# A change to a kernel

A Trainium2 kernel in raw Bass. Each change is traced through the code before it is run; then its result is given, and at the end why.

## The inputs

From the reference program:

~~~python
kernel_name = 'mk_lm_tower_d4_tok_ids768_r4_a88902'
~~~

The reference program's inputs, by name, type and shape:

~~~text
x: int32 [16, 128]
L0_tok_token_emb_table: float32 [119547, 192]
L0_tok_token_type_emb_table: float32 [2, 192]
L0_tok_full_position_emb_table: float32 [128, 192]
L0_attn_Wq: float32 [192, 192]
L0_attn_bq: float32 [192]
L0_attn_Wk: float32 [192, 192]
L0_attn_bk: float32 [192]
L0_attn_Wv: float32 [192, 192]
L0_attn_bv: float32 [192]
L0_ffn_router_w: float32 [16, 192]
L0_ffn_w1: float32 [192, 3072]
L0_ffn_w2: float32 [3072, 192]
L1_attn_norm_w: float32 [192]
L1_attn_norm_b: float32 [192]
L1_attn_in_w: float32 [768, 192]
L1_attn_conv_w: float32 [384, 4]
L1_attn_conv_b: float32 [384]
L1_attn_xproj_w: float32 [44, 384]
L1_attn_dt_w: float32 [384, 12]
L1_attn_dt_b: float32 [384]
L1_attn_A_log: float32 [384, 16]
L1_attn_D: float32 [384]
L1_attn_out_w: float32 [192, 384]
L1_ffn_Wr: float32 [8, 192]
L1_ffn_W1: float32 [8, 768, 192]
L1_ffn_b1: float32 [8, 768]
L1_ffn_W2: float32 [8, 192, 768]
L1_ffn_b2: float32 [8, 192]
L1_ffn_sW1: float32 [768, 192]
L1_ffn_sb1: float32 [768]
L1_ffn_sW2: float32 [192, 768]
L1_ffn_sb2: float32 [192]
L2_attn_w_qkv: float32 [576, 192]
L2_attn_b_qkv: float32 [576]
L2_attn_w_proj: float32 [192, 192]
L2_attn_b_proj: float32 [192]
L2_ffn_P: float32 [8, 192, 16]
L2_ffn_C: float32 [8, 64, 16]
L2_ffn_W1: float32 [8, 64, 16, 32]
L2_ffn_b1: float32 [8, 64, 32]
L2_ffn_W2: float32 [8, 64, 32, 16]
L2_ffn_b2: float32 [8, 64, 16]
L2_ffn_G1: float32 [128, 64]
L2_ffn_g1b: float32 [64]
L2_ffn_G2: float32 [64, 192]
L2_ffn_g2b: float32 [192]
L3_attn_w_qkv: float32 [192, 2304]
L3_attn_scale: float32 [12]
L3_attn_w_out: float32 [768, 192]
L3_attn_b_out: float32 [192]
L3_ffn_switch_w: float32 [192, 8]
L3_ffn_switch_b: float32 [8]
L3_ffn_w1: float32 [8, 192, 768]
L3_ffn_b1: float32 [8, 768]
L3_ffn_w2: float32 [8, 768, 192]
L3_ffn_b2: float32 [8, 192]
~~~

## The kernel

This version passes the check below. Parts that the changes do not touch are left out, as marked.

~~~python
from contextlib import ExitStack
import concourse.bass as bass
from concourse import mybir
F32 = mybir.dt.float32
BF16 = mybir.dt.bfloat16
I32 = mybir.dt.int32
U32 = mybir.dt.uint32
U8 = mybir.dt.uint8
I16 = mybir.dt.int16
BF16_ONE = 0x3F80
ALU = mybir.AluOpType
ACT = mybir.ActivationFunctionType
AX = mybir.AxisListType
P = 128
NB = 16
D = 192
DC = 96
NG = 4
GS = NB // NG
GT = GS * P
T = NB * P
# ... lines 22 to 28 left out
    def round(self, i, per_round, before=0):
# ... lines 30 to 32 left out
    def end_round(self, before=0):
# ... lines 34 to 37 left out
    def step(self, ins):
        self.n += 1
        ins.then_inc(self.sem, 1)
        self.eng.wait_ge(self.sem, self.base + self.n)
class Stage:
# ... lines 43 to 52 left out
    def sb(self, name, shape, dt=F32):
        return self.ctx.enter_context(self.nc.sbuf_tensor(f"{self.name}_{name}", shape, dt))
    def psum(self, name, shape, dt=F32):
        return self.ctx.enter_context(self.nc.psum_tensor(f"{self.name}_{name}", shape, dt))
# ... lines 57 to 61 left out
def along(ap, axis, shape):
    return ap.unsqueeze(axis).to_broadcast(shape)
def embed_stage(nc, m, a):
    with Stage(nc, "emb") as s:
# ... lines 66 to 71 left out
        earlier = s.sb("earlier", [P, P])
# ... lines 73 to 79 left out
        counts = s.psum("counts", [P, 512])
        q_ps = [s.psum(f"q_ps{i}", [P, NW], BF16) for i in range(2)]
        row_ps = s.psum("row_ps", [P, 2, 512])
# ... lines 83 to 90 left out
        def _(sp):
# ... lines 92 to 96 left out
            sp.dma_start(m.ident[:], a["ident"]).then_inc(consts_in, 16)
# ... lines 98 to 127 left out
        def _(act):
            act.wait_ge(consts_in, 80)
            act.wait_ge(q_scaled, 1)
            for k in range(WC):
                nc.scalar.activation(q_diag[:, k, :], m.ident[0:DC, 0:DC], ACT.Copy, scale=q_scale[:, k:k + 1])\
                    .then_inc(q_diags, 1)
            act.wait_ge(q_turns, 1)
            for c in range(2):
                last = nc.scalar.activation(q_turned[:, c, :], q_ps[c][0:DC, :], ACT.Copy)
            last.then_inc(q_kept, 1)
            act.wait_ge(q_rows, 1)
            nc.scalar.activation(q_row[:].rearrange("p (n t) -> p n t", n=2), row_ps[:, :, 0:4 * DC], ACT.Copy)\
                .then_inc(q_kept, 1)
            act.wait_ge(seg_split, 1)
            for b in range(NB):
                last = nc.scalar.activation(second[:, b, :], types[:, 1, :], ACT.Copy, scale=seg_is[:, 1, b:b + 1])
            last.then_inc(second_ready, 1)
        @block.vector
        def _(v):
# ... lines 147 to 151 left out
            c.step(nc.vector.tensor_reduce(q_max[:], q_w[:], AX.X, ALU.max, apply_absolute_value=True))
# ... lines 153 to 155 left out
            c.step(nc.vector.tensor_tensor(q_w[:], q_w[:], along(q_inv[:], 2, full), ALU.mult))
            v.wait_ge(consts_in, 80)
            c.step(nc.vector.tensor_copy(m.bf_ident[:], m.ident[:]))
# ... lines 159 to 189 left out
        c.step(nc.vector.scalar_tensor_tensor(p, p, 1.0 / inverse, x, ALU.add, ALU.mult))
    c.step(nc.vector.tensor_scalar(bits, n, float(1 << 23), float(127 << 23), ALU.mult, ALU.add))
    c.step(nc.vector.scalar_tensor_tensor(x, p, 1.0, bits.bitcast(F32), ALU.add, ALU.mult))
def norm_stage(nc, m, a, name, src=None, router=None, n_routes=0, affine=None, add_src=False, ahead=(), gate=None,
               wide=None, tail=None):
    src = m.h if src is None else src
    HB, RING = NB // 2, 3
    with Stage(nc, name) as s:
        stats = s.sb("stats", [P, NB, 6])
        mean, apart, shifted = (s.sb(n, [P, NB]) for n in ("mean", "apart", "shifted"))
        var = s.sb("var", [P, NB])
# ... lines 201 to 214 stand in the diff
            gate.tiles(s, HB)
        block = s.block()
        def half(k):
            return slice(k * HB, (k + 1) * HB)
        @block.sync
        def _(sp):
            if router is not None:
                sp.dma_start(wr[:], a[router]).then_inc(w_in, 16)
            if affine is not None:
                sp.dma_start(gain[:], a[affine[0]]).then_inc(w_in, 16)
                sp.dma_start(shift[:], a[affine[1]]).then_inc(w_in, 16)
            if gate is not None and gate.bias:
# ... lines 227 to 230 left out
        def _(v):
            c = Chain(v, dve)
            def spread(k):
# ... lines 234 to 240 left out
                c.step(nc.vector.tensor_tensor(apart[:, at], even, odd, ALU.subtract))
# ... lines 242 to 246 left out
                v.sem_inc(var_ready, 1)
                c.step(nc.vector.tensor_scalar(mean[:, at], mean[:, at], 0.5, None, ALU.mult))
            def scales(k):
                at = half(k)
                v.wait_ge(std_ready, k + 1)
                c.step(nc.vector.reciprocal(rstd[:, at], std[:, at]))
                if affine is None:
                    newton_steps(nc, c, rstd[:, at], var[:, at], std[:, at])
                c.step(nc.vector.scalar_tensor_tensor(shifted[:, at], mean[:, at], -1.0, rstd[:, at], ALU.mult, ALU.mult))
                v.sem_inc(scaled, 1)
            def rows(g):
# ... lines 258 to 261 left out
                if affine is not None:
                    x = m.xn[:, at]
                    c.step(last)
                    v.wait_ge(act_rows, g + 1)
                    c.step(nc.vector.tensor_tensor(x, x, along(gain[:], 1, [P, GS, D]), ALU.mult))
                    last = nc.vector.tensor_tensor(x, x, along(shift[:], 1, [P, GS, D]), ALU.add)
                last.then_inc(rows_ready, 1)
            for k in range(2):
                spread(k)
            for k in range(2):
                scales(k)
                if affine is not None and k == 0:
# ... lines 274 to 276 left out
            if gate is not None:
# ... lines 278 to 280 left out
                for k in range(2):
                    v.wait_ge(logits_kept, (k + 1) * NG // 2)
                    gate.steps(nc, c, m, half(k))
            if tail is not None:
                tail(v)
        @block.tensor
        def _(pe):
            def turn(g):
                pe.wait_ge(rows_ready, g + 1)
                pe.wait_ge(act_rows, g + 1)
                if g >= RING:
                    pe.wait_ge(cols_ready, g - RING + 1)
                for t in range(g * GS, (g + 1) * GS):
                    at, x = slice(t % GS * P, (t % GS + 1) * P), m.xn[:, t, :]
                    bank = turned[g % RING]
                    if wide is None:
                        for c in range(2):
                            last = nc.tensor.transpose(bank[0:DC, c, at], x[:, c * DC:(c + 1) * DC], m.ident[:])
                    else:
# ... lines 300 to 331 stand in the diff
                nc.scalar.activation(std[:, half(k)], var[:, half(k)], ACT.Sqrt).then_inc(std_ready, 1)
            def keep_cols(g):
                act.wait_ge(turned_ready, g + 1)
                if wide is None:
                    nc.scalar.activation(m.xt[:, :, g * GT:(g + 1) * GT], turned[g % RING][0:DC], ACT.Copy)\
                        .then_inc(cols_ready, 1)
                else:
                    cols = slice(g * GT, (g + 1) * GT)
                    nc.scalar.activation(wide[:, 0, cols], turned[g % RING][:, 0], ACT.Copy)
                    for row in (0, D - P):
                        last = nc.scalar.activation(wide[row:row + D - P, 1, cols], turned[g % RING][0:D - P, 1],
                                                    ACT.Copy)
                    last.then_inc(cols_ready, 1)
            def rows(g):
                act.wait_ge(scaled, g * GS // HB + 1)
                for t in range(g * GS + GS // 2, (g + 1) * GS):
                    last = nc.scalar.activation(m.xn[:, t, :], src[:, t, :], ACT.Identity, bias=shifted[:, t:t + 1],
                                                scale=rstd[:, t:t + 1])
                last.then_inc(act_rows, 1)
            for k in range(2):
                root(k)
            rows(0)
            for g in range(NG):
                if g + 1 < NG:
# ... lines 356 to 363 stand in the diff
    with Stage(nc, name) as s:
        stats = s.sb("stats", [P, NB, 6])
        mean, apart, shifted, var, std, rstd, plain, second, std2, rstd2 = (
            s.sb(n, [P, NB]) for n in "mean apart shifted var std rstd plain second std2 rstd2".split())
        y = s.sb("y", [P, NB, D])
        gain = s.sb("gain", [P, D])
        shift = s.sb("shift", [P, D])
        turned = [s.psum(f"turned{i}", [P, 2, 512]) for i in range(RING)]
        names = "w_in dve var_ready std_ready scaled second_ready std2_ready y_rows act_rows rows_ready turned_ready cols_ready"
        (w_in, dve, var_ready, std_ready, scaled, second_ready, std2_ready, y_rows, act_rows, rows_ready, turned_ready,
         cols_ready) = (s.sem(n) for n in names.split())
# ... lines 375 to 386 left out
        def _(pool):
            for g in range(NG):
                pool.wait_ge(y_rows, g + 1)
                pool.wait_ge(act_rows, g + 1)
                nc.gpsimd.tensor_tensor(m.h[:, group(g)], m.h[:, group(g)], y[:, group(g)], ALU.add)
        @block.vector
        def _(v):
            c = Chain(v, dve)
            def spread(k):
# ... lines 396 to 400 left out
                c.step(nc.vector.tensor_tensor(apart[:, at], even, odd, ALU.subtract))
# ... lines 402 to 407 left out
                v.sem_inc(var_ready, 1)
                c.step(nc.vector.tensor_scalar(mean[:, at], mean[:, at], 0.5, None, ALU.mult))
            def first_scales(k):
                at = half(k)
                v.wait_ge(std_ready, k + 1)
# ... lines 413 to 415 left out
                v.sem_inc(scaled, 1)
# ... lines 417 to 425 left out
            def second_rows(g):
                v.wait_ge(y_rows, g + 1)
                v.wait_ge(act_rows, g + 1)
# ... lines 429 to 433 left out
                nc.vector.tensor_tensor(x, x, along(shift[:], 1, [P, GS, D]), ALU.add).then_inc(rows_ready, 1)
# ... lines 435 to 449 left out
        def _(pe):
            for g in range(NG):
                pe.wait_ge(rows_ready, g + 1)
                if g >= RING:
                    pe.wait_ge(cols_ready, g - RING + 1)
                for t in range(g * GS, (g + 1) * GS):
                    at, x = slice(t % GS * P, (t % GS + 1) * P), m.xn[:, t, :]
                    for c in range(2):
                        last = nc.tensor.transpose(turned[g % RING][0:DC, c, at], x[:, c * DC:(c + 1) * DC], m.ident[:])
                last.then_inc(turned_ready, 1)
        @block.scalar
        def _(act):
            def rows(g):
                act.wait_ge(scaled, g * GS // HB + 1)
# ... lines 464 to 466 left out
                last.then_inc(act_rows, 1)
            for k in range(2):
                act.wait_ge(var_ready, k + 1)
                nc.scalar.activation(std[:, half(k)], var[:, half(k)], ACT.Sqrt).then_inc(std_ready, 1)
# ... lines 471 to 476 left out
            for g in range(NG):
                act.wait_ge(turned_ready, g + 1)
                nc.scalar.activation(m.xt[:, :, g * GT:(g + 1) * GT], turned[g % RING][0:DC], ACT.Copy)\
                    .then_inc(cols_ready, 1)
class Gate:
# ... lines 482 to 484 left out
    def tiles(self, s, n):
# ... lines 486 to 488 left out
        self.e, self.rank, self.whole, self.part = (s.sb(x, [P, n, E]) for x in ("e", "rank", "whole", "part"))
# ... lines 490 to 492 left out
    def rank_steps(self, nc, c, vals):
# ... lines 494 to 502 left out
        c.step(nc.vector.tensor_reduce(self.rank[:], self.work[:], AX.X, ALU.add))
    def steps(self, nc, c, m, at):
        E, full = self.E, [P, self.n, self.E]
        lg, share, top_v, e, rank = m.logits[:, at, 0:E], m.gate[:, at, 0:E], self.top_v, self.e, self.rank
        if self.bias:
            c.step(nc.vector.tensor_tensor(lg, lg, along(self.bias_sb[:], 1, full), ALU.add))
        c.step(nc.vector.tensor_reduce(top_v[:], lg, AX.X, ALU.max))
        c.step(nc.vector.tensor_tensor(e[:], lg, along(top_v[:], 2, full), ALU.subtract))
        if not self.soft_first:
            self.rank_steps(nc, c, lg)
        exp_steps(nc, c, *(t[:].rearrange("p t e -> p (t e)") for t in (e, self.whole, self.part, self.bits)))
        if self.soft_first:
            c.step(nc.vector.tensor_reduce(top_v[:], e[:], AX.X, ALU.add))
            c.step(nc.vector.reciprocal(top_v[:], top_v[:]))
            c.step(nc.vector.tensor_tensor(e[:], e[:], along(top_v[:], 2, full), ALU.mult))
# ... lines 518 to 522 left out
        if self.keep_probs:
            c.step(nc.vector.tensor_reduce(m.prob_max[:, at], e[:], AX.X, ALU.max))
            c.step(nc.vector.tensor_copy(m.chosen[:, at], rank[:]))
        else:
            c.step(nc.vector.tensor_reduce(top_v[:], share, AX.X, ALU.add))
            c.step(nc.vector.reciprocal(top_v[:], top_v[:]))
            c.step(nc.vector.tensor_tensor(share, share, along(top_v[:], 2, full), ALU.mult))
class Loads:
    pass
def experts_stage(nc, m, a, name, tiles, func, w1_sb, w2_sb, w_in, wide, gate):
# ... lines 533 to 536 left out
    REST = D - P
    with Stage(nc, name) as s:
        ht = [s.sb(f"ht{i}", [P, GT]) for i in range(NHT)]
        up = [s.psum(f"up{i}", [P, 512]) for i in range(NUP)]
        dn = [s.psum(f"dn{i}", [P, GS, 256]) for i in range(2)]
# ... lines 542 to 553 left out
        def _(pe):
            def up_products(g, p):
                cols = slice(g * GT, (g + 1) * GT)
                for f in (2 * p, 2 * p + 1):
# ... lines 558 to 560 left out
                    nc.tensor.matmul(up[k % NUP][:], w1_sb[:, 0, f, :], wide[:, 0, cols], start=True, stop=False)
                for f in (2 * p, 2 * p + 1):
                    rows = slice(REST * (f % 2), REST * (f % 2 + 1))
                    nc.tensor.matmul(up[(g * NT + f) % NUP][:], w1_sb[rows, 1, f, :], wide[rows, 1, cols],
# ... lines 565 to 894 left out
def retention_stage(nc, m, w, scratch):
    ends = [sum(RET_GROUPS[:i + 1]) - 1 for i in range(len(RET_GROUPS))]
    with Stage(nc, "ret") as s:
        wq, wk, wkv, bq, bk, bkv, decay, mean_w, w_in = (w.wq, w.wk, w.wkv, w.bq, w.bk, w.bkv, w.decay, w.mean_w,
                                                          w.w_in)
# ... lines 900 to 930 left out
        def _(pe):
# ... lines 932 to 981 left out
            def variances(i):
# ... lines 983 to 985 left out
                nc.tensor.matmul(o_ps[:, 432:432 + n], mean_w[:], rsq[:].rearrange("p b h -> p (b h)")[:, 0:n],
                                 start=True, stop=True).then_inc(var_ready, 1)
# ... lines 988 to 1005 left out
        def _(act):
# ... lines 1007 to 1015 left out
            def roots(i):
                act.wait_ge(eps_added, i + 1)
                n = RET_GROUPS[i]
                nc.scalar.activation(std[:, 0:n], var[:, 0:n], ACT.Sqrt).then_inc(std_ready, 1)
            def keep_turned(b):
                act.wait_ge(ot_ready, b + 1)
                act.wait_ge(o_ready, b)
                nc.scalar.activation(turned_o[:], sc[:, 0:HG, HG * P:], ACT.Copy).then_inc(ot_kept, 1)
# ... lines 1024 to 1033 left out
        def _(v):
# ... lines 1035 to 1054 left out
            def sums(i):
                n = RET_GROUPS[i]
                v.wait_ge(o_added, ends[i] + 1)
                nc.vector.tensor_reduce(rs[:, 0:n], o[:, batches(i)], AX.X, ALU.add).then_inc(rs_ready, 1)
            def centre(i):
                n = RET_GROUPS[i]
                heads = [P, n, H0, HD0]
                x, part = o[:, batches(i)], sq[:, 0:n]
# ... lines 1063 to 1068 left out
                nc.vector.tensor_reduce(rsq[:, 0:n], part, AX.X, ALU.add).then_inc(rsq_ready, 1)
            def scaled(i):
                n = RET_GROUPS[i]
                heads = [P, n, H0, HD0]
                x = o[:, batches(i)]
                spread = o_ps[:, 432:432 + n * H0].rearrange("p (b h) -> p b h", h=H0)
                v.wait_ge(var_ready, i + 1)
                nc.vector.tensor_scalar(var[:, 0:n], spread, LN_EPS, None, ALU.add).then_inc(eps_added, 1)
                v.wait_ge(std_ready, i + 1)
                c.step(nc.vector.reciprocal(inv[:, 0:n], std[:, 0:n]))
                newton_steps(nc, c, inv[:, 0:n], var[:, 0:n], std[:, 0:n])
                nc.vector.tensor_tensor(x, x, along(inv[:, 0:n], 3, heads), ALU.mult).then_inc(normed, 1)
# ... lines 1081 to 1112 left out
def switch_stage(nc, m, a):
    with Stage(nc, "sw") as s:
# ... lines 1115 to 1124 left out
        wide = s.sb("wide", [P, NB * D])
# ... lines 1126 to 1146 left out
        REST = D - P
# ... lines 1148 to 1198 left out
        def _(pe):
            nc.tensor.transpose(col_ps[0:NB, 0:P], m.prob_max[:], m.ident[:]).then_inc(turned, 1)
# ... lines 1201 to 1221 left out
            def up_products(e):
                pe.wait_ge(kept_x, e + 1)
                for p in range(F7 // 2):
# ... lines 1225 to 1230 left out
                    for k in pair:
                        part = slice(REST * (k % 2), REST * (k % 2 + 1))
# ... lines 1233 to 1254 left out
        def _(act):
            act.wait_ge(turned, 1)
            nc.scalar.activation(p_col[:], col_ps[0:NB, 0:P], ACT.Copy).then_inc(copied, 1)
# ... lines 1258 to 1267 left out
        def _(v):
# ... lines 1269 to 1323 left out
            def keep_o(e):
# ... lines 1325 to 1327 left out
                nc.vector.tensor_tensor(o[e % 2][:], dn[0:SLOT_P, 0:SLOT_T, 0:D],
                                        along(b2[0:SLOT_P, e, :], 1, [SLOT_P, SLOT_T, D]), ALU.add).then_inc(o_ready, 1)
# ... lines 1330 to 1369 left out
    def step(self, ins):
        self.need(self.mark(ins))
# ... lines 1372 to 1388 left out
def split_w1(nc, v, w, h):
    x, part = w.w1[:, h], [p[:, h] for p in w.w1_part]
    base = 3 * h
    v.wait_ge(w.w1_in[h], 16)
    nc.vector.tensor_copy(part[0], x).then_inc(w.split_own, 1)
    v.wait_ge(w.split_own, base + 1)
    nc.vector.tensor_tensor(x, x, part[0], ALU.subtract).then_inc(w.split_own, 1)
    v.wait_ge(w.split_own, base + 2)
    nc.vector.tensor_copy(part[1], x).then_inc(w.split_own, 1)
    v.wait_ge(w.split_own, base + 3)
    nc.vector.tensor_tensor(part[2], x, part[1], ALU.subtract).then_inc(w.w1_split, 1)
def codes_stage(nc, m, a, w):
    with Stage(nc, "cod") as s:
# ... lines 1402 to 1452 left out
        def _(sp):
# ... lines 1454 to 1466 left out
            def bring_gates(g, k):
# ... lines 1468 to 1470 left out
                sp.dma_start(wide_gates[:, step % GRING].rearrange("p j t -> p (j t)"),
                             along(m.gate_scratch[g % 2, k // HT, k % HT].rearrange("e j t -> e (j t)"), 0,
                                   [SH, ET, QD * GT])).then_inc(gates_in[step % GRING], 16)
# ... lines 1474 to 1487 left out
        def _(pe):
# ... lines 1489 to 1561 left out
            def down(step):
# ... lines 1563 to 1637 left out
        def _(act):
# ... lines 1639 to 1641 left out
            def keep_first(n, dst, src):
                act.wait_ge(first_ready, n + 1)
                nc.scalar.activation(dst, src(first_bank[n % len(first_bank)]), ACT.Copy).then_inc(first_kept, 1)
# ... lines 1645 to 1652 left out
            def high_z(g):
                nc.scalar.activation(z_part[0][:], z, ACT.Copy).then_inc(z_high, 1)
            def mid_z(g):
                act.wait_ge(z_rest_ready, g + 1)
                nc.scalar.activation(z_part[1][:], z_rest, ACT.Copy).then_inc(z_mid, 1)
# ... lines 1658 to 1660 left out
            def high_w(g, t):
                act.wait_ge(weighted, GS * g + t + 1)
                nc.scalar.activation(part_of(0, t), by_block(t), ACT.Copy).then_inc(w_high, 1)
            def mid_w(g, t):
                act.wait_ge(w_rest, GS * g + t + 1)
                nc.scalar.activation(part_of(1, t), by_block(t), ACT.Copy).then_inc(w_mid, 1)
            def keep_comb(n):
# ... lines 1668 to 1670 left out
                nc.scalar.activation(comb_t[:, n % 2, :], comb[:], ACT.Copy).then_inc(comb_kept, 1)
# ... lines 1672 to 1745 left out
        def _(v):
# ... lines 1747 to 1749 left out
            def rest_z(g):
# ... lines 1751 to 1753 left out
                nc.vector.tensor_tensor(z_rest, z, z_part[0][:], ALU.subtract).then_inc(z_rest_ready, 1)
            def low_z(g):
                v.wait_ge(z_mid, g + 1)
                nc.vector.tensor_tensor(z_part[2][:], z_rest, z_part[1][:], ALU.subtract).then_inc(z_low, 1)
# ... lines 1758 to 1761 left out
            def shift(g, t):
# ... lines 1763 to 1765 left out
                nc.vector.tensor_tensor(ex[:, cols, :], lg[:, cols, :], along(best[:, cols, 0], 2, full),
                                        ALU.subtract).then_inc(shifted, 1)
# ... lines 1768 to 1789 left out
            def rest_w(g, t):
                v.wait_ge(w_high, GS * g + t + 1)
                nc.vector.tensor_tensor(by_block(t), by_block(t), part_of(0, t), ALU.subtract).then_inc(w_rest, 1)
            def low_w(g, t):
                v.wait_ge(w_mid, GS * g + t + 1)
                nc.vector.tensor_tensor(part_of(2, t), by_block(t), part_of(1, t), ALU.subtract).then_inc(w_low, 1)
# ... lines 1796 to 1806 left out
            def add_out(g, i):
                n = tail_turn(g) + 1 + i
                v.wait_ge(misc_ready, n + 1)
                at = m.h[:, g * GS + 2 * i:g * GS + 2 * i + 2, :].rearrange("p t d -> p (t d)")
                nc.vector.tensor_tensor(at, at, misc[:, 0:2 * D], ALU.add).then_inc(misc_kept, 1)
# ... lines 1812 to 1834 left out
            nc.vector.tensor_tensor(b2_part[2][:], b2, b2_part[1][:], ALU.subtract).then_inc(b2_ready, 1)
# ... lines 1836 to 1913 left out
def mamba_stage(nc, m, w):
    NIT = ROUNDS_M * DS
    with Stage(nc, "mam") as s:
        in_w, conv_w, conv_b, xproj, dt_w, dt_b = w.in_w, w.conv_w, w.conv_b, w.xproj, w.dt_w, w.dt_b
        decay, skip, out_w, pick, w_in = w.decay, w.skip, w.out_w, w.pick, w.w_in
# ... lines 1919 to 2135 left out
        def _(act):
            def keep_pre(c, bank, ready, kept, n):
                act.wait_ge(ready, n + 1)
                nc.scalar.activation(u_pre[:, c, :, PAD:PAD + P], by_seq(bank), ACT.Copy).then_inc(kept, 1)
# ... lines 2140 to 2142 left out
            def keep_dbl(r, bank, ready, kept, n):
                act.wait_ge(ready, n + 1)
                nc.scalar.activation(dbl[:], bank, ACT.Copy).then_inc(dbl_kept, 1)
                nc.scalar.activation(c_part[r % 2][:], bank[0:CP, :], ACT.Copy).then_inc(kept, 1)
# ... lines 2147 to 2150 left out
            def mid_c(r):
                act.wait_ge(c_rest_ready, r + 1)
                rows = slice(C_ROWS[2], CP)
                nc.scalar.activation(c_mid[rows, :], c_rest[rows, :], ACT.Copy)
                rows = slice(C_ROWS[1], C_ROWS[2])
                nc.scalar.activation(c_part[r % 2][rows, :], c_rest[rows, :], ACT.Copy).then_inc(c_mid_ready, 1)
# ... lines 2157 to 2216 left out
        def _(v):
# ... lines 2218 to 2229 left out
            def weight(it):
# ... lines 2231 to 2233 left out
                nc.vector.tensor_tensor(x, x, along(c_ps[:], 1, [P, FAR, MT]), ALU.mult).then_inc(weighted, 1)
# ... lines 2235 to 2245 left out
            def add_out(g, i, n):
                v.wait_ge(misc_ready, n + 1)
                at = m.h[:, g * MS + 2 * i:g * MS + 2 * i + 2, :].rearrange("p t d -> p (t d)")
                nc.vector.scalar_tensor_tensor(at, misc[:, 0:2 * D], 0.5, at, ALU.mult, ALU.add)\
                    .then_inc(misc_kept, 1)
# ... lines 2251 to 2257 left out
            for r in range(ROUNDS_M):
                for n in range(DS):
# ... lines 2260 to 2275 left out
                    if r and r % 2 == 0 and 11 <= n < 13:
                        add_out(r // 2 - 1, n - 11, uses_before(r) + OUT_USE + n - 11)
            finish(ROUNDS_M - 1)
            for i in range(2):
                add_out(MG - 1, i, uses_before(ROUNDS_M) + i)
# ... lines 2281 to 2289 left out
        w.w_in = s.sem("w_in")
# ... lines 2291 to 2301 left out
BAR = 1.0e30
NRING = 3
NVAL = 4
def attention_stage(nc, m, a, w):
    BH = 3
    with Stage(nc, "att") as s:
        wq, wk, wv, wo, bo, scale, diag, w_in = w.wq, w.wk, w.wv, w.wo, w.bo, w.scale, w.diag, w.w_in
# ... lines 2309 to 2311 left out
        neg = [s.sb(f"neg{i}", [P, H3, P]) for i in range(NRING)]
        se = [s.sb(f"se{i}", [P, P]) for i in range(NRING)]
        probs = [s.sb(f"probs{i}", [P, H3, P]) for i in range(2)]
        down = [s.sb(f"down{i}", [P, H3]) for i in range(2)]
        total = [s.sb(f"total{i}", [P, H3]) for i in range(2)]
        part = [s.sb(f"part{i}", [P, H3]) for i in range(2)]
# ... lines 2318 to 2321 left out
        wide = s.psum("wide", [P, 4, 512])
        narrow = s.psum("narrow", [P, 2, 512])
        out_ps = s.psum("out_ps", [P, 512])
        se_ps = s.psum("se_ps", [P, 512])
        names = ("bo_added turned_sign q_ready qk_copied v_ready v_copied sc_ready dots_ready searched lifted exped "
                 "parted probs_ready pt_ready pt_copied ot_ready ot_copied out_ready out_kept out_added dve").split()
        (bo_added, turned_sign, q_ready, qk_copied, v_ready, v_copied, sc_ready, dots_ready, searched, lifted, exped,
         parted, probs_ready, pt_ready, pt_copied, ot_ready, ot_copied, out_ready, out_kept, out_added, dve) = (
# ... lines 2330 to 2334 left out
        heads = [P, H3, P]
# ... lines 2336 to 2341 left out
        def _(pool):
            c = Chain(pool, pool_own)
            def logits(b):
                pool.wait_ge(searched, b + 1)
                if b >= 2:
                    pool.wait_ge(pt_ready, b - 1)
                x, cut = probs[b % 2][:], neg[b % NRING][:]
                nc.gpsimd.tensor_tensor(x, along(se[b % NRING][:], 1, heads), cut, ALU.subtract).then_inc(plain, 1)
            def bar(b):
                x, cut = probs[b % 2][:], neg[b % NRING][:]
                pool.wait_ge(plain, b + 1)
                c.step(nc.gpsimd.tensor_scalar(cut, cut, -BAR, -BIG, ALU.min, ALU.max))
                c.step(nc.gpsimd.tensor_scalar(cut, cut, BAR, 1.1, ALU.add, ALU.mult))
                nc.gpsimd.tensor_tensor(x, x, cut, ALU.add).then_inc(barred, 1)
            def add_out(b):
# ... lines 2357 to 2367 stand in the diff
        def _(pe):
            def q_and_k(b):
                at = slice(b * P, (b + 1) * P)
                pe.wait_ge(dots_ready, b)
                if b > 3:
                    pe.wait_ge(pt_copied, b - 3)
                for n, wqk in enumerate((wq, wk)):
                    for i in range(HP):
                        for c in range(2):
                            last = nc.tensor.matmul(wide[:, 2 * n + i // BH, (i % BH) * P:(i % BH + 1) * P],
                                                    wqk[:, c, i * P:(i + 1) * P], m.xt[:, c, at],
                                                    start=(c == 0), stop=(c == 1))
                last.then_inc(q_ready, 1)
            def values(b):
# ... lines 2382 to 2385 left out
                for n in range(2):
                    for c in range(2):
                        last = nc.tensor.matmul(narrow[:, n, 0:BH * P], m.xt[:, c, at],
                                                wv[:, c, n * BH * P:(n + 1) * BH * P], start=(c == 0), stop=(c == 1))
                last.then_inc(v_ready, 1)
            def dots(b):
                pe.wait_ge(qk_copied, b + 1)
                for n in range(4):
                    nc.tensor.matmul(wide[:, n, 0:BH * P], m.ident[:], diag[:].rearrange("p i t -> p (i t)"),
                                     start=True, stop=False)
                for i in range(HP):
                    for j in range(2):
                        rows = slice(HD3 * j, HD3 * (j + 1))
                        nc.tensor.matmul(wide[:, 2 * j + i // BH, (i % BH) * P:(i % BH + 1) * P],
# ... lines 2400 to 2403 left out
            def turn(b):
                pe.wait_ge(probs_ready, b + 1)
                pe.wait_ge(dots_ready, min(b + 4, NB))
                for n in range(H3):
                    last = nc.tensor.transpose(wide[:, n // BH, (n % BH) * P:(n % BH + 1) * P], probs[b % 2][:, n, :],
                                               m.ident[:])
                last.then_inc(pt_ready, 1)
# ... lines 2411 to 2446 left out
        def _(act):
            def keep_qkv(b):
                act.wait_ge(q_ready, b + 1)
                for i in range(HP):
                    nc.scalar.activation(q[:, i, :], wide[:, i // BH, (i % BH) * P:(i % BH + 1) * P], ACT.Copy,
                                         scale=scale[:, i:i + 1])
                nc.scalar.activation(k_sb[:].rearrange("p (n i) t -> p n (i t)", n=2), wide[:, 2:4, 0:BH * P],
                                     ACT.Copy).then_inc(qk_copied, 1)
                act.wait_ge(v_ready, b + 1)
                nc.scalar.activation(val[b % NVAL][:].rearrange("p (n t) -> p n t", n=2), narrow[:, :, 0:BH * P],
                                     ACT.Copy).then_inc(v_copied, 1)
            def keep_dots(b):
                act.wait_ge(sc_ready, b + 1)
                if b >= NRING:
                    act.wait_ge(lifted, b - NRING + 1)
                nc.scalar.activation(se[b % NRING][:], se_ps[:, 0:P], ACT.Copy, scale=-1.0 / H3)
                nc.scalar.activation(neg[b % NRING][:].rearrange("p (n i) t -> p n (i t)", n=4), wide[:, :, 0:BH * P],
                                     ACT.Copy).then_inc(dots_ready, 1)
            def exponents(b):
                x = probs[b % 2]
                act.wait_ge(lifted, b + 1)
                for n in range(H3):
                    last = nc.scalar.activation(x[:, n, :], x[:, n, :], ACT.Exp, bias=down[b % 2][:, n:n + 1],
                                                accum_out=total[b % 2][:, n:n + 1])
                last.then_inc(exped, 1)
            def normalise(b):
                x = probs[b % 2]
                act.wait_ge(parted, b + 1)
                for n in range(H3):
                    last = nc.scalar.activation(x[:, n, :], x[:, n, :], ACT.Copy, scale=part[b % 2][:, n:n + 1])
                last.then_inc(probs_ready, 1)
            def keep_turned(b):
                act.wait_ge(pt_ready, b + 1)
                nc.scalar.activation(pt[:].rearrange("p (n i) t -> p n (i t)", n=4), wide[:, :, 0:BH * P], ACT.Copy)\
                    .then_inc(pt_copied, 1)
            def keep_mixed(b):
                act.wait_ge(ot_ready, b + 1)
                nc.scalar.activation(ot[:].rearrange("p (n i) t -> p n (i t)", n=2), narrow[:, :, 0:BH * P],
                                     ACT.Copy).then_inc(ot_copied, 1)
            def keep_row(b):
                act.wait_ge(out_ready, b + 1)
                act.wait_ge(out_added, b)
                nc.scalar.activation(out_row[:], out_ps[:, 0:D], ACT.Copy).then_inc(out_kept, 1)
# ... lines 2490 to 2493 left out
                if b < 2:
                    keep_dots(b)
            for b in range(NB + 1):
                if b + 2 < NB:
                    keep_dots(b + 2)
                if b:
                    keep_turned(b - 1)
                    keep_mixed(b - 1)
                if b < NB:
                    exponents(b)
                if b:
# ... lines 2505 to 2511 stand in the diff
            c = Chain(v, dve)
            def highest(b):
                v.wait_ge(barred, b + 1)
                nc.vector.tensor_reduce(down[b % 2][:], probs[b % 2][:], AX.X, ALU.max, negate=True).then_inc(lifted, 1)
# ... lines 2516 to 2521 stand in the diff
            for b in range(NB):
                v.wait_ge(dots_ready, b + 1)
                if b:
                    v.wait_ge(searched, b)
                cut = neg[b % NRING]
                for r in range(ROUNDS):
                    v.sem_inc(apart, 1)
                    for n in range(H3):
                        last = nc.vector.max(top[:, n, :], cut[:, n, :])
                    c.step(last)
                    if b and r == ROUNDS - 1:
                        invert(b - 1)
                    v.sem_inc(apart, 1)
                    for n in range(H3):
                        rev = cut[:, n, ::-1]
                        last = nc.vector.match_replace(rev, top[:, n, :], rev, -BIG)
                    if r < ROUNDS - 1:
                        c.step(last)
                        if b and r == 1:
# ... lines 2541 to 2548 stand in the diff
        w.wq, w.wk, w.wv = (s.sb(n, [DC, 2, H3 * HD3]) for n in ("wq", "wk", "wv"))
        w.wo, w.bo = s.sb("wo", [P, HP, D]), s.sb("bo", [P, D])
        w.scale, w.diag = s.sb("scale", [P, HP]), s.sb("diag", [P, 3, P])
        w.w_in = s.sem("w_in")
        norm_stage(nc, m, a, "n6", ahead=[
            (x[:], n, w.w_in) for x, n in ((w.wq, "A_wq"), (w.wk, "A_wk"), (w.wv, "A_wv"), (w.wo, "A_wo"), (w.bo, "A_bo"),
                                           (w.scale, "A_scale"), (w.diag, "A_diag"))])
        attention_stage(nc, m, a, w)
QEPS, QMAX = 1.1920929e-07, 127.0
NQ8, NW = 3 * D, 4 * D
# ... lines 2559 to 2568 left out
def quant_steps(nc, c, out, x, inv, work):
    if inv is None:
# ... lines 2571 to 2575 left out
def quant_qkv_stage(nc, m, a, z):
    N, NACC = NQ8 // 2, 3
    with Stage(nc, "qq") as s:
# ... lines 2579 to 2582 left out
        xt = [s.sb(f"xt{i}", [DC, 2, P], BF16) for i in range(2)]
# ... lines 2584 to 2586 left out
        t_ps = [s.psum(f"t_ps{i}", [P, 1024], BF16) for i in range(2)]
        acc = [s.psum(f"acc{i}", [P, 2, 512]) for i in range(NACC)]
# ... lines 2589 to 2598 left out
        def _(pe):
# ... lines 2600 to 2607 left out
            def products(t):
# ... lines 2609 to 2611 left out
                for n in range(2):
                    for c in range(2):
                        last = nc.tensor.matmul(acc[t % NACC][:, n, 0:N], xt[t % 2][:, c, :],
# ... lines 2615 to 2623 left out
        def _(act):
            for t in range(NB):
# ... lines 2626 to 2628 left out
                nc.scalar.activation(xt[t % 2][:].rearrange("p c t -> p (c t)"), t_ps[t % 2][0:DC, 0:2 * P], ACT.Copy)\
                    .then_inc(copied, 1)
        @block.vector
        def _(v):
            c = Chain(v, dve)
            nc.vector.tensor_reduce(x_max[:], m.xn[:], AX.XY, ALU.max, apply_absolute_value=True).then_inc(x_maxed, 1)
# ... lines 2635 to 2645 left out
            for t in range(NB):
# ... lines 2647 to 2651 left out
                if t % GS == GS - 1:
                    g = t // GS
                    c.step(nc.vector.tensor_reduce(parts[:, g], z.qkv[:, g * GS:t + 1].rearrange("p t n -> p n t"), AX.X,
                                                   ALU.max, apply_absolute_value=True))
            c.step(nc.vector.tensor_reduce(most[:], parts[:].rearrange("p g n -> p n g"), AX.X, ALU.max))
            c.step(nc.vector.tensor_tensor(most[:], most[:], z.acc_row[:], ALU.mult))
            nc.vector.tensor_reduce(all_max[:], most[:], AX.X, ALU.max).then_inc(maxed, 1)
# ... lines 2659 to 2673 left out
def quant_heads_stage(nc, m, a, z):
    NH, W = H0, HG * P
    with Stage(nc, "qh") as s:
        scaled = s.sb("scaled", [P, NQ8])
# ... lines 2678 to 2687 left out
        down = [s.sb(f"down{i}", [P, NH]) for i in range(2)]
        mx, esum, fac, cand, ok = (s.sb(n, [P, NH]) for n in ("mx", "esum", "fac", "cand", "ok"))
        shift, rnd = s.sb("shift", [P, 1]), s.sb("rnd", [P, 1])
        t_ps = s.psum("t_ps", [P, 1024], BF16)
        sc = s.psum("sc", [P, HJ, 512])
        smt_ps = s.psum("smt_ps", [P, 2, 1024], BF16)
        ctx_ps = s.psum("ctx_ps", [P, 512])
# ... lines 2695 to 2700 left out
        heads = [P, NH, P]
# ... lines 2702 to 2749 left out
        def _(act):
            def turn_qk(b):
                act.wait_ge(qkt_ready, b + 1)
                act.wait_ge(sc_ready, b)
                nc.scalar.activation(qkt[:].rearrange("p n g t -> p (n g t)"), t_ps[:, 0:2 * W], ACT.Copy)\
                    .then_inc(qkt_copied, 1)
            def lower(b):
# ... lines 2757 to 2759 left out
                for n in range(NH):
                    j, g = n // HG, n % HG
                    last = nc.scalar.activation(x[b % 2][:, n, :], sc[:, j, g * P:(g + 1) * P], ACT.Identity,
                                                bias=down[b % 2][:, n:n + 1])
# ... lines 2764 to 2779 left out
            def weights(b):
                act.wait_ge(floored, b + 1)
                act.wait_ge(smt_ready, b)
                nc.scalar.activation(flat(sm), top_byte(whole), ACT.Copy).then_inc(sm_ready, 1)
            def turn_weights(b):
                act.wait_ge(smt_ready, b + 1)
                act.wait_ge(ctx_ready, b)
                nc.scalar.activation(smt[:].rearrange("p (n k) t -> p n (k t)", n=2), smt_ps[:, :, 0:6 * P], ACT.Copy)\
                    .then_inc(smt_copied, 1)
            def keep_context(b):
                act.wait_ge(ctx_ready, b + 1)
                nc.scalar.activation(z.ctx[:, b, :], ctx_ps[:, 0:D], ACT.Copy).then_inc(ctx_kept, 1)
# ... lines 2792 to 2812 left out
        def _(v):
# ... lines 2814 to 2829 left out
            def maxima(b):
# ... lines 2831 to 2833 left out
                nc.vector.tensor_scalar(down[b % 2][:], mx[:], -1.0, -7.5, ALU.mult, ALU.add).then_inc(max_ready, 1)
# ... lines 2835 to 2848 left out
            def floors(b):
# ... lines 2850 to 2862 left out
                nc.vector.tensor_tensor(whole[:], x[b % 2][:], along(fac[:], 2, heads), ALU.mult).then_inc(floored, 1)
# ... lines 2864 to 2878 left out
def quant_out_stage(nc, m, a, z):
    with Stage(nc, "qo") as s:
# ... lines 2881 to 2889 left out
        w_in, maxed, shared, c8_ready, turned, copied, multiplied, summed, dve = (
            s.sem(n) for n in "w_in maxed shared c8_ready turned copied multiplied summed dve".split())
# ... lines 2892 to 2932 left out
        def _(v):
# ... lines 2934 to 2950 left out
            for g in range(NG):
                at = slice(g * GS, (g + 1) * GS)
                v.wait_ge(multiplied, GS * (g + 1))
                part, h = work[:, at], m.h[:, at]
# ... lines 2955 to 2970 left out
        z.b_row, z.w_in = s.sb("b_row", [P, NQ8]), s.sem("w_in")
# ... lines 2972 to 3001 left out
        for at in C_ROWS:
# ... lines 3003 to 3116 left out
    for at in C_ROWS:
# ... lines 3118 to 3142 left out
        w.w_in = s.sem("w_in")
# ... lines 3144 to 3148 left out
def s_l0ffn(nc, m, a):
    tiles = [1] * 8 + [2] * 8
    with Stage(nc, "x1w") as s:
        w1_sb, w2_sb = s.sb("w1", [P, 2, sum(tiles), P]), s.sb("w2", [P, sum(tiles), D])
        wide = s.sb("wide", [P, 2, T])
        w_in = s.sem("w_in")
# ... lines 3155 to 3186 left out
        m.xt = s.sb("xt", [DC, 2, T])
        m.ident = s.sb("ident", [P, P])
# ... lines 3189 to 3216 left out
~~~

## The check

Each version is built for the chip and then run in the instruction-level simulator with its race detector on. The run must end, and the outputs must be finite and agree with the reference within bounds. A version can fail by a data race, a semaphore race, a deadlock, NaN or inf, wrong values, a read of memory that it has not written, or a refusal by the build. The simulator fills memory that was never written with NaN and refuses most reads of bytes that still belong to an earlier tile.

## Change 1, to the kernel above

~~~diff
--- before.py
+++ after.py
@@ -201,14 +201,16 @@
         std = s.sb("std", [P, NB])
         rstd = s.sb("rstd", [P, NB])
         turned = [s.psum(f"turned{i}", [P, 2, 512]) for i in range(RING)]
-        route_ps = [s.psum(f"route_ps{i}", [P, 512]) for i in range(2)]
+        line_ps, back_ps = (s.psum(n, [P, 512]) for n in ("line_ps", "back_ps"))
         if router is not None:
             wr = s.sb("wr", [DC if wide is None else P, 2, n_routes])
+            line = s.sb("line", [n_routes, GT])
         if affine is not None:
             gain = s.sb("gain", [P, D])
             shift = s.sb("shift", [P, D])
-        names = "w_in dve var_ready std_ready scaled rows_ready act_rows turned_ready cols_ready routed logits_kept"
-        (w_in, dve, var_ready, std_ready, scaled, rows_ready, act_rows, turned_ready, cols_ready, routed,
+        names = ("w_in dve var_ready std_ready scaled rows_ready act_rows turned_ready cols_ready lined line_kept backed "
+                 "logits_kept")
+        (w_in, dve, var_ready, std_ready, scaled, rows_ready, act_rows, turned_ready, cols_ready, lined, line_kept, backed,
          logits_kept) = (s.sem(n) for n in names.split())
         bias_in = s.sem("bias_in")
         if gate is not None:
@@ -300,32 +302,48 @@
                         nc.tensor.transpose(bank[:, 0, at], x[:, 0:P], m.ident[:])
                         last = nc.tensor.transpose(bank[0:D - P, 1, at], x[:, P:D], m.ident[:])
                 last.then_inc(turned_ready, 1)
-            def routes(g):
+            def in_line(g):
                 pe.wait_ge(cols_ready, g + 1)
-                if g >= 2:
-                    pe.wait_ge(logits_kept, g - 1)
-                for t in range(g * GS, (g + 1) * GS):
-                    for c in range(2):
-                        at = (t % GS) * n_routes
-                        rows_c = DC if wide is None else (P, D - P)[c]
-                        last = nc.tensor.matmul(route_ps[g % 2][:, at:at + n_routes],
-                                                (m.xt if wide is None else wide)[0:rows_c, c, t * P:(t + 1) * P],
-                                                wr[0:rows_c, c, :], start=(c == 0), stop=(c == 1))
-                last.then_inc(routed, 1)
+                if g:
+                    pe.wait_ge(line_kept, g)
+                for c in range(2):
+                    rows_c = DC if wide is None else (P, D - P)[c]
+                    last = nc.tensor.matmul(line_ps[0:n_routes, :], wr[0:rows_c, c, :],
+                                            (m.xt if wide is None else wide)[0:rows_c, c, g * GT:(g + 1) * GT],
+                                            start=(c == 0), stop=(c == 1))
+                last.then_inc(lined, 1)
+            def turn_back(g):
+                pe.wait_ge(line_kept, g + 1)
+                if g:
+                    pe.wait_ge(logits_kept, g)
+                for t in range(GS):
+                    at = t * n_routes
+                    last = nc.tensor.transpose(back_ps[:, at:at + n_routes], line[:, t * P:(t + 1) * P],
+                                               m.ident[0:n_routes, 0:n_routes])
+                last.then_inc(backed, 1)
             if router is not None:
                 pe.wait_ge(w_in, 16)
             for g in range(NG):
                 turn(g)
                 if router is not None and g:
-                    routes(g - 1)
+                    in_line(g - 1)
+                if router is not None and g >= 2:
+                    turn_back(g - 2)
             if router is not None:
-                routes(NG - 1)
+                in_line(NG - 1)
+                turn_back(NG - 2)
+                turn_back(NG - 1)
         @block.scalar
         def _(act):
+            def keep_line(g):
+                act.wait_ge(lined, g + 1)
+                if g:
+                    act.wait_ge(backed, g)
+                nc.scalar.activation(line[:], line_ps[0:n_routes, :], ACT.Copy).then_inc(line_kept, 1)
             def keep_logits(g):
-                act.wait_ge(routed, g + 1)
+                act.wait_ge(backed, g + 1)
                 nc.scalar.activation(m.logits[:, g * GS:(g + 1) * GS, 0:n_routes],
-                                     route_ps[g % 2][:, 0:GS * n_routes].rearrange("p (t e) -> p t e", e=n_routes),
+                                     back_ps[:, 0:GS * n_routes].rearrange("p (t e) -> p t e", e=n_routes),
                                      ACT.Copy).then_inc(logits_kept, 1)
             def root(k):
                 act.wait_ge(var_ready, k + 1)
@@ -356,8 +374,12 @@
                     rows(g + 1)
                 keep_cols(g)
                 if router is not None and g:
-                    keep_logits(g - 1)
+                    keep_line(g - 1)
+                if router is not None and g >= 2:
+                    keep_logits(g - 2)
             if router is not None:
+                keep_line(NG - 1)
+                keep_logits(NG - 2)
                 keep_logits(NG - 1)
 def twice_normed_stage(nc, m, a, name, affine, ahead=()):
     HB, RING = NB // 2, 3
@@ -2357,11 +2379,12 @@
                 pool.wait_ge(out_kept, b + 1)
                 nc.gpsimd.tensor_tensor(m.h[:, b, :], m.h[:, b, :], out_row[:], ALU.add).then_inc(out_added, 1)
             pool.wait_ge(bo_added, 1)
-            for b in range(NB):
+            for b in range(NB - 1):
                 logits(b)
                 bar(b)
                 if b >= 2:
                     add_out(b - 2)
+            add_out(NB - 3)
             add_out(NB - 2)
             add_out(NB - 1)
         @block.tensor
@@ -2505,7 +2528,7 @@
                     keep_row(b - 1)
                 if b + 3 < NB:
                     keep_qkv(b + 3)
-                if b < NB:
+                if b + 1 < NB:
                     normalise(b)
         @block.vector
         def _(v):
@@ -2516,6 +2539,19 @@
             def invert(b):
                 v.wait_ge(exped, b + 1)
                 nc.vector.reciprocal(part[b % 2][:], total[b % 2][:]).then_inc(parted, 1)
+            def last_logits():
+                b = NB - 1
+                x, cut = probs[b % 2][:], neg[b % NRING][:]
+                v.wait_ge(searched, b + 1)
+                v.wait_ge(pt_ready, b - 1)
+                c.step(nc.vector.tensor_tensor(x, along(se[b % NRING][:], 1, heads), cut, ALU.subtract))
+                c.step(nc.vector.scalar_tensor_tensor(x, cut, BAR, x, ALU.add, ALU.min))
+                nc.vector.tensor_reduce(down[b % 2][:], x, AX.X, ALU.max, negate=True).then_inc(lifted, 1)
+            def last_normalise():
+                b = NB - 1
+                x = probs[b % 2][:]
+                v.wait_ge(parted, b + 1)
+                nc.vector.tensor_tensor(x, x, along(part[b % 2][:], 2, heads), ALU.mult).then_inc(probs_ready, 1)
             v.wait_ge(w_in, 112)
             nc.vector.tensor_scalar(scale[:], scale[:], -1.0, None, ALU.mult).then_inc(turned_sign, 1)
             nc.vector.tensor_tensor(m.h[:], m.h[:], along(bo[:], 1, [P, NB, D]), ALU.add).then_inc(bo_added, 1)
@@ -2541,8 +2577,9 @@
                             highest(b - 1)
                     else:
                         last.then_inc(searched, 1)
-            highest(NB - 1)
+            last_logits()
             invert(NB - 1)
+            last_normalise()
 def s_l3attn(nc, m, a):
     with Stage(nc, "attw") as s:
         w = Loads()
~~~

### Trace

1. Hunks in diff order.
 - Norm stage allocation: `route_ps` (two banks) becomes `line_ps` and `back_ps` (one bank each). `line` [n_routes, 512] is new in SBUF. Semaphore `routed` becomes `lined`, `line_kept`, `backed`.
 - PE: `routes` becomes `in_line` (router weights stationary, 512 tokens moving) and `turn_back` (four transposes).
 - ACT: `keep_line` is new, `keep_logits` reads `back_ps`, and the loop order changes.
 - Attention Pool loop runs `range(NB - 1)`, with `add_out(NB - 3)` after it.
 - Attention ACT skips `normalise(NB-1)`.
 - Attention DVE gains `last_logits` and `last_normalise`; the final `highest(NB - 1)` goes.

2. Space and names. `turned` has three tiles of [P, 2, 512] fp32, 4 KiB each, so 6 banks; the two new tiles bring 8 of 8, as before. `line` costs 2 KiB per partition; the SBUF total cannot be formed from the printed lines. The names string holds 13 words and the tuple 13 targets. `line` exists only if a router is given, and only router branches use it.

3. Operand shapes. `in_line` has stationary `wr[0:rows_c, c, :]` [K, n_routes], moving [K, 512] fp32, and output `line_ps[0:n_routes, :]`, exactly one bank. The old `GS * n_routes` columns in a 512-wide bank imply n_routes ≤ 128, so the output partitions fit. K is 96 twice, or 128 then 64, the same rows as the old product. `turn_back` has in [n_routes, 128], identity [n_routes, n_routes], out [128, n_routes]. With in.T @ identity the shapes agree, and the fp32 output matches the fp32 input.

4. Does packing four transposes in one bank lose data? The Trainium skill's PSUM page says `first_mm` clears bits, not bytes, and that packed transposes do not accumulate. The four column ranges t·n_routes are disjoint. `line_ps` holds one group at a time: start at c=0, stop at c=1. Values are sound.

5. Layout of logits: `back_ps` column t·n_routes+e holds token t·P+p of group g, route e. `keep_logits` rearranges "(t e)", so m.logits[p, g·GS+t, e] is unchanged.

6. Can PE and ACT lock? PE order: turn0; turn1, line0; turn2, line1, back0; turn3, line2, back1; line3, back2, back3. ACT order: rows0, rows1, cols0; rows2, cols1, keep_line0; rows3, cols2, keep_line1, keep_logits0; cols3, keep_line2, keep_logits1; keep_line3, keep_logits2, keep_logits3.
 - line0 needs cols_ready 1. keep_line0 needs lined 1.
 - line1 needs cols_ready 2 and line_kept 1; back0 needs line_kept 1. keep_line1 needs lined 2 and backed 1, neither needing later ACT work.
 - turn3 needs act_rows 4 (rows3 precedes cols2) and cols_ready 1. cols3 needs turned_ready 4.
 - line2 needs cols_ready 3 and line_kept 2. back1 needs line_kept 2 and logits_kept 1, from keep_logits0. keep_line2 needs lined 3, backed 2.
 - line3 needs cols_ready 4, line_kept 3. back2 needs logits_kept 2, from keep_logits1 which follows keep_line2. keep_line3 needs lined 4, backed 3; keep_logits2 then gives logits_kept 3, and back3 needs that with line_kept 4.
 Every wait is met by an earlier event.

7. Buffer reuse with single buffers. `line_ps` rewritten by line g waits `line_kept, g`, the read of group g-1. `line` rewritten by keep_line g waits `backed, g`, the transposes of g-1. `back_ps` rewritten by back g waits `logits_kept, g`. Each write-after-read has its wait, and the same waits keep PE and ACT off one bank. The gate still waits logits_kept 2 and 4, and four increments remain.

8. Pool loop. Old add_out calls: 0..13 in the loop, then 14, 15. New: b = 0..14 gives 0..12, then 13, 14, 15. All sixteen stay in order. `barred` now ends at 15; DVE's in-loop `highest(b - 1)` reaches b-1 = 14, needing 15. The call that needed 16 is removed. `keep_row(14)` needs out_added 14, given by add_out(13) after bar(14), with no dependence on block 15.

9. Removed waits for block 15. Pool `logits` waited `searched` 16 and `pt_ready` 14; `last_logits` waits both. probs[1] was last read by turn(13), which gives pt_ready 14. se[0] and neg[0] were written by keep_dots(15), and DVE passed `dots_ready` 16 at the top of its last trip. down[1] was last read by exponents(13), which precedes turn(13). No further keep_dots writes neg[0] or se[0].

10. Same-engine order on DVE: the subtraction and the min are each `c.step`ped with a wait, so the reduce reads finished data. The match_replace results are covered by `searched` on the last of the in-order queue. `heads` and `Chain c` are in scope.

11. Is the bar formula equivalent? Old: an ordinary entry clamps to -BAR, contributes 0, and leaves se - cut. A replaced entry -BIG gives a huge negative sum. New: min(cut + BAR, se - cut). An ordinary entry gives about 1e30 against se - cut, leaving the latter. A replaced entry gives -BIG + BAR against se + BIG, leaving the former. A large positive entry in `cut` would also leave se - cut. The old clamp order requires BIG above BAR; BIG's line is left out. The exponent of the barred entry is 0 either way, with no inf added.

12. `last_normalise`: `invert(15)` waits exped 16, so all exponents in probs[1] and total[1] are done, ACT being strict FIFO. Then parted 16 orders the reciprocal before the multiply. The product equals the former per-head scale. Both SBUF inputs start at partition 0, so no quadrant mismatch arises.

13. `probs_ready` now has two incrementing engines. Could DVE's increment satisfy PE's wait for 15? normalise(14) raises 15; turn(14) raises pt_ready 15; ACT's keep_turned(14) waits it before exponents(15); exped 16 then frees DVE. The DVE increment always follows PE's wait of 15, so the sixteenth cannot be confused.

14. Liveness of the tail: ACT at b=15 waits lifted 16 (last_logits), then keep_row(14). At b=16 it waits pt_ready 16 from turn(15), which waits probs_ready 16 from DVE. DVE needs only exped 16, already issued. The chain ends.

15. Forecast: no fault found. The riskiest new access is DVE's in-place write of probs[1], closed by `v.wait_ge(pt_ready, b - 1)` and `exped`; next is the single `line` buffer, closed by `act.wait_ge(backed, g)`. Residual risk is SBUF space and a router tie flipped by the swapped operand order. The change should pass.

Verdict before the run: it passes the check (chance of passing: 88 in 100).

### Result

The version passed the check. It also gave the right result on a Trainium2 chip.

## Why change 1 passed

A near version failed with a data race:

~~~text
PsumBankConflict: PSUM bank conflict (core 0): PE WRITE(n1_back_ps) and the earlier Activation READ(n1_back_ps) both use PSUM bank 7, partitions 0-31, and nothing orders them: the earlier instruction is Activation instruction #164 and engine PE is only synchronized with Activation instructions through #163.
Prior Instruction I-2162 : ACT Activation wait:S[n1_backed]>=1 out=[dt.float32@held_logits_set:[[256, 128], [1, 64]]] in=[dt.float32@n1_back_ps_set:[[512, 128], [1, 64]], 0, 1, 0] func=ActivationFunctionType.Copy  update:S[n1_logits_kept]++1
[cut]
~~~

From that version to this one:

~~~diff
--- before.py
+++ after.py
@@ -315,8 +315,8 @@
             def turn_back(g):
                 pe.wait_ge(line_kept, g + 1)
-                if g >= 2:
-                    pe.wait_ge(logits_kept, g - 1)
+                if g:
+                    pe.wait_ge(logits_kept, g)
                 for t in range(GS):
-                    at = (g % 2 * GS + t) * n_routes
+                    at = t * n_routes
                     last = nc.tensor.transpose(back_ps[:, at:at + n_routes], line[:, t * P:(t + 1) * P],
                                                m.ident[0:n_routes, 0:n_routes])
@@ -343,7 +343,6 @@
             def keep_logits(g):
                 act.wait_ge(backed, g + 1)
-                at = g % 2 * GS * n_routes
                 nc.scalar.activation(m.logits[:, g * GS:(g + 1) * GS, 0:n_routes],
-                                     back_ps[:, at:at + GS * n_routes].rearrange("p (t e) -> p t e", e=n_routes),
+                                     back_ps[:, 0:GS * n_routes].rearrange("p (t e) -> p t e", e=n_routes),
                                      ACT.Copy).then_inc(logits_kept, 1)
             def root(k):
~~~

The place most easily broken is the single PSUM bank `back_ps`, which PE writes and ACT reads for every group. In this version `turn_back(g)` issues `pe.wait_ge(logits_kept, g)` for g ≥ 1, so the transposes of group g start only after ACT's read of group g-1 has completed.

The near version gave alternate groups two separate column ranges of the bank, `at = (g % 2 * GS + t) * n_routes`, and waited only from g = 2, for `logits_kept` ≥ g - 1. The bytes were disjoint, but the bank was not. Its message names ACT #164, which waits `S[n1_backed]>=1` and updates `n1_logits_kept`: that is `keep_logits(0)`. PE was synchronized only through #163. The PE write is `turn_back(1)`, which there had no `logits_kept` wait: `turn_back(0)` precedes that read through `backed`, and from g = 2 the wait covers it. The printed part of the message does not give its id.

The deciding rule is the PSUM page's: guard by bank and 32-partition quadrant, not by address, since two engines on one bank and quadrant collide even at disjoint columns. The message applies it to bank 7, partitions 0-31. The replaced `routes` could wait for `g - 1` because `route_ps[g % 2]` alternated between two banks.

`line_ps` is held likewise by `pe.wait_ge(line_kept, g)`.

The trace in hindsight. Step 7 decided it: "`back_ps` rewritten by back g waits `logits_kept, g`", together with its remark that these waits keep PE and ACT off one bank. Step 6 shows that this tighter wait does not lock PE and ACT. Step 15 ranked `probs[1]` as riskiest and `line` next, while the near failure lay in `back_ps`. Step 11 rested on the value of `BIG`, whose line is left out, and step 2 formed no SBUF total. The pass settles both of those doubts, and the router-tie doubt for the inputs run.

To carry over. When double-buffered PSUM banks become one bank shared by a PE writer and an ACT reader, check that each write waits for the read of the immediately preceding group, even where the column ranges are disjoint.
